# A change to a kernel

A Trainium2 kernel in raw Bass. Each change is traced through the code before it is run; then its result is given, and at the end why.

## The inputs

From the reference program:

~~~python
kernel_name = 'mk_adj_ffn_d1_adj_r2_e9e28b'
~~~

The reference program's inputs, by name, type and shape:

~~~text
x: float32 [4096, 128]
adj: int32 [4096, 4096]
L0_gnn_weight: float32 [256, 128]
L0_gnn_bias: float32 [128]
L0_ffn_Wr: float32 [128, 8]
L0_ffn_br: float32 [8]
L0_ffn_W1: float32 [8, 128, 256]
L0_ffn_b1: float32 [8, 256]
L0_ffn_W2: float32 [8, 256, 128]
L0_ffn_b2: float32 [8, 128]
L0_ffn_gamma: float32 [128]
L0_ffn_beta: float32 [128]
~~~

## The kernel

This version passes the check below. Parts that the changes do not touch are left out, as marked.

~~~python
import math
from contextlib import ExitStack
import concourse.bass as bass
from concourse import mybir
from concourse.alu_op_type import AluOpType as ALU
F32 = mybir.dt.float32
F32R = mybir.dt.float32r
F16 = mybir.dt.float16
I32 = mybir.dt.int32
U32 = mybir.dt.uint32
ACT = mybir.ActivationFunctionType
AX = mybir.AxisListType
def gnn_moe_kernel(nc, x, adj, gnn_weight, gnn_bias, Wr, br, W1, b1, W2, b2, gamma, beta, out):
    P = 128
    Q, L = 4, 32
    N, D = x.shape
    E, _, F = W1.shape
    T = N // P
    QS = N // Q
    NB = T // 2
    BR = QS // NB
    SPLIT = 4096.0
    EPS = 1e-5
    CAPACITY = float(math.ceil(N * 1.25 / E))
    TOPK = 2
    NC = F // P
    HC = TOPK * NC
    TC = 4
    NF = T // TC
    FW = TC * P
    PEEL = 5
    with ExitStack() as ctx:
        def sb(name, shape, dt=F32):
            return ctx.enter_context(nc.sbuf_tensor(name, shape, dt))
        def sem(name):
            return ctx.enter_context(nc.semaphore(name))
        adj_raw = [sb(f"adj_raw{s}", [P, Q, 2, QS], I32) for s in range(2)]
        adj_pair = sb("adj_pair", [P, Q, QS, 2], F16)
        adj_t = [sb(f"adj_t{s}", [P, Q, L, 2 * L], F16) for s in range(2)]
        deg_part = [sb(f"deg_part{s}", [P, Q, 2]) for s in range(2)]
        deg_spread = [sb(f"deg_spread{s}", [P, 2, Q, L // 2, 2]) for s in range(2)]
        xs_parts = sb("xs_parts", [P, T, 2, D], F16)
        x_res = sb("x_res", [P, T, D])
# ... lines 44 to 49 left out
        b1_all = sb("b1_all", [P, E * NC])
        wg = sb("wg", [P, 2, D])
# ... lines 52 to 60 left out
        neg_half = sb("neg_half", [P, 8])
# ... lines 62 to 68 left out
        mv2 = [sb(f"mv2_{s}", [P, 2, 2]) for s in range(2)]
        var2 = sb("var2", [P, 2])
        rstd2 = [sb(f"rstd2_{s}", [P, 2]) for s in range(2)]
        rdeg = sb("rdeg", [P, 2])
        agg_sb = sb("agg_sb", [P, 2 * P])
        xs_t = sb("xs_t", [P, 2 * P])
        col_sum = sb("col_sum", [P, NB])
        route = sb("route", [P, 24, E])
        top_idx = sb("top_idx", [P, 8], U32)
        b1_sel = sb("b1_sel", [P, TOPK, NC])
# ... lines 79 to 84 left out
        w1_all = free[:, 0:E * F]
        w2_all = free[:, E * F:E * F + E * NC * D].rearrange("p (k d) -> p k d", k=E * NC)
        b2_all = free[:, E * F + E * NC * D:E * F + E * NC * D + E * D]
        free1 = adj_raw[1][:, :, :, :].rearrange("p k e s -> p (k e s)").bitcast(F32)
        def slots(n):
            return [free1[:, (n + s) * FW:(n + s + 1) * FW].rearrange("p (t d) -> p t d", t=TC) for s in range(2)]
# ... lines 91 to 95 left out
        bank = [ctx.enter_context(nc.psum_tensor(f"bank{i}", [P, 512], F32)) for i in range(8)]
        p_agg = [bank[0], bank[1]]
        p_xst, p_xnt, p_nb, p_self, p_deg = bank[2], bank[3], bank[4], bank[5], bank[6]
        p_logit = bank[7]
        x_in = sem("x_in")
        weights_in = sem("weights_in")
        eps_set = sem("eps_set")
        late_in = sem("late_in")
        xn2_kept = sem("xn2_kept")
        adj_in = [[sem(f"adj_in{s}_{e}") for e in range(2)] for s in range(2)]
        consts_done = sem("consts_done")
# ... lines 107 to 112 left out
        low_done = sem("low_done")
        cast_done = sem("cast_done")
        turned = sem("turned")
        spread_done = sem("spread_done")
        agg_done = sem("agg_done")
        xst_done = sem("xst_done")
        agg_copied = sem("agg_copied")
        proj_done = sem("proj_done")
        self_added = sem("self_added")
        x2_done = sem("x2_done")
        bn2_done = sem("bn2_done")
        stats2_done = sem("stats2_done")
# ... lines 125 to 128 left out
        xnt_copied = sem("xnt_copied")
        xn_lo_done = sem("xn_lo_done")
        w1_ready = sem("w1_ready")
        beta_added = sem("beta_added")
        chain = sem("chain")
        wr_scaled = sem("wr_scaled")
        b1_turned = sem("b1_turned")
# ... lines 136 to 138 left out
        sel_done = sem("sel_done")
# ... lines 140 to 150 left out
        stored = [sem(f"stored{s}") for s in range(2)]
        x_q = x.rearrange("(q b a) f -> q a b f", q=Q, b=T, a=L)
        out_q = out.rearrange("(q b a) f -> q a b f", q=Q, b=T, a=L)
        adj_v = adj.rearrange("(k n c e) (q s) -> n e q c k s", k=Q, n=NB, c=L, e=2, q=Q)
        block = ctx.enter_context(nc.Block())
        def live(b):
            return not isinstance(b, int) or 0 <= b < NB
        def load_adj(eng, b, s, e, q):
            eng.dma_start(adj_raw[s][32 * q:32 * q + 32, :, e, :], adj_v[b, e, q]).then_inc(adj_in[s][e], 16)
        @block.sync
        def _(sp):
            for q in range(2):
                sp.dma_start(x_res[32 * q:32 * q + 32, :, :], x_q[q]).then_inc(x_in, 16)
            for s in range(2):
                for e in range(2):
                    for q in range(2):
                        load_adj(sp, s, s, e, q)
            with sp.Fori(2, NB - 1, 2) as b0:
                for s in range(2):
                    b = b0 + s
                    for e in range(2):
                        sp.wait_ge(cast_done, 8 * b - 12 + 4 * e)
                        for q in range(2):
                            load_adj(sp, b, s, e, q)
            for f in range(NF):
                sp.wait_ge(result_done, TC * (f + 1))
                for q in range(Q):
                    sp.dma_start(out_q[q][:, TC * f:TC * f + TC, :], result[f % 2][32 * q:32 * q + 32, :, :])\
                      .then_inc(stored[f % 2], 16)
            for s in range(2):
                sp.wait_ge(stored[s], 16 * Q * NF // 2)
        @block.scalar
        def _(act):
            for q in range(2, Q):
                act.dma_start(x_res[32 * q:32 * q + 32, :, :], x_q[q]).then_inc(x_in, 16)
            for s in range(2):
                for e in range(2):
                    for q in range(2, Q):
                        load_adj(act, s, s, e, q)
            for g in range(4):
                act.wait_ge(norm1_done, 8 * (g + 1))
                act.activation(xs_parts[:, 8 * g:8 * g + 8, 0, :], xs[:, 8 * g:8 * g + 8, :], ACT.Copy)\
                   .then_inc(high_done, 1)
            def refill(g, s, e, q):
                if e == 0 and live(g + 1) and (not isinstance(g, int) or g >= 1):
                    act.wait_ge(cast_done, 8 * g)
                    load_adj(act, g + 1, 1 - s, 1, q)
                if e == 1 and live(g + 2):
                    act.wait_ge(cast_done, 8 * g + 4)
                    load_adj(act, g + 2, s, 0, q)
            def step(g, s):
                if live(g):
                    if not isinstance(g, int) or g >= 2:
                        act.wait_ge(spread_done, 2 * g - 2)
                    for e in range(2):
                        act.wait_ge(adj_in[s][e], 32 * (g - s) + 64)
                        for k in range(Q):
                            if e == 0 and (not isinstance(g, int) or g >= 1):
                                act.wait_ge(turned, 4 * g - 3 + k)
                            act.activation(adj_pair[:, k, :, e], adj_raw[s][:, k, e, :], ACT.Copy,
                                           accum_out=deg_part[s][:, k, e:e + 1]).then_inc(cast_done, 1)
                            if k < 2:
                                refill(g, s, e, 2 + k)
                if live(g - 4):
                    b = g - 4
                    act.wait_ge(xnt_done, b + 1)
                    act.activation(xn_hi[:, bass.ds(b * 2 * P, 2 * P)], p_xnt[:, 0:2 * P], ACT.Copy,
                                   accum_out=col_sum[:, bass.ds(b, 1)]).then_inc(xnt_copied, 1)
                if live(g - 1):
                    b = g - 1
                    if not isinstance(b, int) or b >= 1:
                        act.wait_ge(proj_done, b)
                    act.wait_ge(agg_done, b + 1)
                    act.activation(agg_sb[:, :].rearrange("p (h k a) -> p k h a", h=2, k=Q),
                                   p_agg[1 - s][:, 0:2 * P].rearrange("p (k h a) -> p k h a", k=Q, h=2), ACT.Copy)\
                       .then_inc(agg_copied, 1)
                    act.wait_ge(xst_done, b + 1)
                    act.activation(xs_t[:, :], p_xst[:, 0:2 * P], ACT.Copy).then_inc(agg_copied, 1)
            for g in range(PEEL):
                step(g, g % 2)
            with act.Fori(PEEL, NB - 4, 2) as g0:
                for j in range(2):
                    step(g0 + j, (PEEL + j) % 2)
# ... lines 234 to 236 left out
            act.activation(route[:, 2, :], route[:, 0, :], ACT.Exp, bias=route[:, 1, 0:1],
                           accum_out=route[:, 3, 0:1]).then_inc(exp_done, 1)
            act.wait_ge(exp_asked, 2)
            act.activation(route[:, 10, :], route[:, 8, :], ACT.Exp, bias=route[:, 9, 0:1],
                           accum_out=route[:, 11, 0:1]).then_inc(exp_done, 1)
            act.wait_ge(exp_asked, 3)
            act.activation(route[:, 15, 0:TOPK], route[:, 13, 0:TOPK], ACT.Exp, bias=route[:, 14, 0:1],
                           accum_out=route[:, 16, 0:1]).then_inc(exp_done, 1)
            act.wait_ge(sel_done, 1)
            def gelus(f, s):
                for k in range(HC):
                    act.wait_ge(hid_mm_done, HC * f + k + 1)
                    if k == 0 and (not isinstance(f, int) or f >= 2):
                        act.wait_ge(y_mm_done, TC * f - TC)
                    act.activation(hid[s][k], bank[k][:, :], ACT.Gelu, bias=b1_sel[:, k // NC, k % NC:k % NC + 1])\
                       .then_inc(gelu_done, 1)
# ... lines 253 to 258 left out
        def _(pool):
# ... lines 260 to 268 left out
            pool.memset(ident[:, :], 0.0).then_inc(pool_step, 1)
            pool.memset(neg_half[:, :], -0.5).then_inc(pool_step, 1)
            pool.memset(eps_const[:, :], EPS).then_inc(eps_set, 1)
            pool.memset(split_const[:, :], SPLIT).then_inc(consts_done, 1)
            pool.wait_ge(pool_step, 2)
            pool.affine_select(out=ident[:, :], in_=ident[:, :], compare_op=ALU.not_equal, fill=1.0, base=0,
                               pattern=[[-1, P]], channel_multiplier=1).then_inc(consts_done, 1)
            pool.wait_ge(consts_done, 2)
            pool.tensor_copy(ident16[:, :], ident[:, :]).then_inc(consts_done, 1)
            pool.tensor_tensor(lane_mask[:, :], ident[:, 0:L], ident[:, L:2 * L], ALU.add).then_inc(pool_step, 1)
            for q in range(2, Q):
                pool.wait_ge(pool_step, q + 1)
# ... lines 281 to 283 left out
            for g in range(4):
                r = rstd1[:, 8 * g:8 * g + 8]
                pool.wait_ge(stats1_done, 8 * (g + 1))
                pool.tensor_scalar(r, mv1[:, 8 * g:8 * g + 8, 1], EPS, None, ALU.add).then_inc(pool_step, 1)
                pool.wait_ge(pool_step, 5 + 3 * g + 1)
                pool.tensor_tensor(r, r, neg_half[:, 0:8], ALU.pow).then_inc(pool_step, 1)
                pool.wait_ge(pool_step, 5 + 3 * g + 2)
                pool.tensor_scalar(r, r, SPLIT, None, ALU.mult).then_inc(pool_step, 1)
                pool.wait_ge(pool_step, 5 + 3 * g + 3)
                pool.engine_nop().then_inc(rstd1_done, 1)
            def step(g, s):
                if live(g - 3):
                    b = g - 3
                    pool.wait_ge(stats2_done, 2 * b + 2)
                    pool.tensor_tensor(var2[:, :], mv2[1 - s][:, :, 1], eps_const[:, 0:2], ALU.add).then_inc(var2_done, 1)
                    pool.wait_ge(var2_done, b + 1)
                    pool.tensor_tensor(rstd2[1 - s][:, :], var2[:, :], neg_half[:, 0:2], ALU.pow)\
                        .then_inc(rstd2_done, 1)
                if live(g):
                    pool.wait_ge(cast_done, 8 * g + 8)
                    if not isinstance(g, int) or g >= 2:
                        pool.wait_ge(proj_done, g - 1)
                    for h in range(2):
                        pool.tensor_tensor(
                            deg_spread[s][:, h, :, :, :],
                            lane_mask[:, 16 * h:16 * h + 16].unsqueeze(1).unsqueeze(3).broadcast_to([P, Q, 16, 2]),
                            deg_part[s][:, :, :].unsqueeze(2).broadcast_to([P, Q, 16, 2]), ALU.mult)\
                            .then_inc(spread_done, 1)
                if live(g - 3):
                    pool.wait_ge(norm2_done, 2 * b + 2)
                    pool.tensor_copy(xs[:, bass.ds(2 * b, 2), :], xn_stage[1 - s][:, :, :]).then_inc(xn2_kept, 1)
                    pool.tensor_tensor(x_res[:, bass.ds(2 * b, 2), :], x2_stage[1 - s][:, :, :], beta_all[:, :].unsqueeze(1).broadcast_to([P, 2, D]), ALU.add)\
                        .then_inc(beta_added, 1)
            pool.wait_ge(weights_in, 16 * 7)
            pool.wait_ge(eps_set, 1)
            pool.wait_ge(low_done, 4)
            for g in range(PEEL):
                step(g, g % 2)
            with pool.Fori(PEEL, NB - 2, 2) as g0:
                for j in range(2):
                    step(g0 + j, (PEEL + j) % 2)
            step(NB - 1, 1)
            pool.wait_ge(cast_done, 8 * (NB - 1))
            pool.dma_start(w1_all.rearrange("d (e f) -> d e f", e=E), W1.rearrange("e d f -> d e f"))\
                .then_inc(late_in, 16)
            pool.dma_start(w2_all, W2.rearrange("e (c f) d -> f (e c) d", c=NC)).then_inc(late_in, 16)
            pool.dma_start(b2_all, b2.rearrange("e d -> (e d)").partition_broadcast(P)).then_inc(late_in, 16)
            for g in range(NB, NB + 3):
                step(g, g % 2)
            def skips(f, s):
                pool.tensor_tensor(skip[s], xs[:, bass.ds(TC * f, TC), :],
                                   b2_sel[:, :].unsqueeze(1).broadcast_to([P, TC, D]), ALU.add)\
                    .then_inc(skip_done, 1)
            def rstds(f, s):
                pool.wait_ge(stats3_done, TC * (f + 1))
                pool.tensor_tensor(var3[s][:, :], mv3[s][:, :, 1], eps_const[:, :], ALU.add).then_inc(var3_done, 1)
                pool.wait_ge(var3_done, f + 1)
                pool.tensor_tensor(rstd3[s][:, :], var3[s][:, :], neg_half[:, 0:TC], ALU.pow)\
                    .then_inc(rstd3_done, 1)
            pool.wait_ge(sel_done, 1)
            pool.wait_ge(xn2_kept, NB)
            skips(0, 0)
            skips(1, 1)
# ... lines 347 to 354 left out
        def _(dve):
            dve.wait_ge(x_in, 16 * Q)
            for b0 in range(0, T, 4):
                for b in range(b0, b0 + 4):
                    dve.bn_stats(bn6[:, b, :], x_res[:, b, :]).then_inc(bn1_done, 1)
                for b in range(b0, b0 + 4):
                    dve.wait_ge(bn1_done, b + 1)
                    dve.bn_aggr(mv1[:, b, :], bn6[:, b, :]).then_inc(stats1_done, 1)
            for g in range(4):
                dve.wait_ge(rstd1_done, g + 1)
                for b in range(8 * g, 8 * g + 8):
                    dve.tensor_scalar(xs[:, b, :], x_res[:, b, :], mv1[:, b, 0:1], rstd1[:, b:b + 1],
                                      ALU.subtract, ALU.mult).then_inc(norm1_done, 1)
            for g in range(4):
                dve.wait_ge(high_done, g + 1)
                dve.wait_ge(norm1_done, 8 * (g + 1))
                dve.tensor_tensor(xs_parts[:, 8 * g:8 * g + 8, 1, :], xs[:, 8 * g:8 * g + 8, :],
                                  xs_parts[:, 8 * g:8 * g + 8, 0, :], ALU.subtract).then_inc(low_done, 1)
            def turn(g, s, k):
                dve.wait_ge(cast_done, 8 * g + 5 + k)
                dve.transpose(adj_t[s][:, k, :, :].rearrange("p b r -> p (b r)").bitcast(U32),
                              adj_pair[:, k, :, :].rearrange("p s e -> p (s e)").bitcast(U32)).then_inc(turned, 1)
            def residual_and_stats(b, s):
                dve.wait_ge(proj_done, b + 1)
                if not isinstance(b, int) or b >= 2:
                    dve.wait_ge(beta_added, b - 1)
                dve.scalar_tensor_tensor(x2_stage[s][:, :, :], p_self[:, 0:2 * P].rearrange("p (h d) -> p h d", h=2),
                                         1.0 / SPLIT, x_res[:, bass.ds(2 * b, 2), :], ALU.mult, ALU.add).then_inc(self_added, 1)
                dve.reciprocal(rdeg[:, :], p_deg[:, 0:2]).then_inc(self_added, 1)
                dve.wait_ge(self_added, 2 * b + 2)
                for h in range(2):
                    xh = x2_stage[s][:, h, :]
                    dve.scalar_tensor_tensor(xh, p_nb[:, h * P:h * P + P], rdeg[:, h:h + 1], xh,
                                             ALU.mult, ALU.add).then_inc(x2_done, 1)
                dve.wait_ge(x2_done, 2 * b + 2)
                for h in range(2):
                    dve.bn_stats(bn6b[:, h, :], x2_stage[s][:, h, :]).then_inc(bn2_done, 1)
            def aggregate_stats(s):
                for h in range(2):
                    dve.bn_aggr(mv2[s][:, h, :], bn6b[:, h, :]).then_inc(stats2_done, 1)
            def normalise(b, s):
                dve.wait_ge(rstd2_done, b + 1)
                dve.wait_ge(stats2_done, 2 * b + 2)
                if not isinstance(b, int) or b >= 2:
                    dve.wait_ge(xnt_done, b - 1)
                    dve.wait_ge(xn2_kept, b - 1)
                for h in range(2):
                    dve.tensor_scalar(xn_stage[s][:, h, :],
                                      x2_stage[s][:, h, :],
                                      mv2[s][:, h, 0:1], rstd2[s][:, h:h + 1],
                                      ALU.subtract, ALU.mult).then_inc(norm2_done, 1)
            def low_part(b):
                dve.wait_ge(xnt_copied, b + 1)
                cols = bass.ds(b * 2 * P, 2 * P)
                dve.tensor_tensor(xn_lo[:, cols], p_xnt[:, 0:2 * P], xn_hi[:, cols].bitcast(F32), ALU.subtract)\
                   .then_inc(xn_lo_done, 1)
            def step(g, s):
                if live(g - 3):
                    dve.wait_ge(bn2_done, 2 * g - 4)
                if live(g):
                    if not isinstance(g, int) or g >= 2:
                        dve.wait_ge(agg_done, g - 1)
                    turn(g, s, 0)
                if live(g - 3):
                    aggregate_stats(1 - s)
                if live(g):
                    turn(g, s, 1)
                    turn(g, s, 2)
                if live(g - 3):
                    normalise(g - 3, 1 - s)
                if live(g):
                    turn(g, s, 3)
                if live(g - 2):
                    residual_and_stats(g - 2, s)
                if live(g - 4):
                    low_part(g - 4)
            for g in range(PEEL):
                step(g, g % 2)
            with dve.Fori(PEEL, NB - 2, 2) as g0:
                for j in range(2):
                    step(g0 + j, (PEEL + j) % 2)
# ... lines 436 to 438 left out
            def link(ins):
                links[0] += 1
                ins.then_inc(chain, 1)
                dve.wait_ge(chain, links[0])
            def row(i, n=E):
                return route[:, i, 0:n]
            dve.wait_ge(weights_in, 16 * 7)
            dve.wait_ge(b1_turned, 1)
            link(dve.tensor_copy(b1_all[:, :], p_logit[:, P:P + E * NC]))
            dve.wait_ge(xnt_copied, NB)
            link(dve.reduce_sum(row(20, 1), col_sum[:, :], AX.X))
            dve.tensor_scalar(row(21), wr[:, :], row(20, 1), 1.0 / (N * SPLIT), ALU.mult, ALU.mult).then_inc(wr_scaled, 1)
            dve.wait_ge(logits_done, 1)
            link(dve.tensor_tensor(row(0), p_logit[:, 0:E], br_all[:, :], ALU.add))
            link(dve.reduce_max(row(17, 1), row(0), AX.X))
            dve.tensor_scalar(row(1, 1), row(17, 1), -1.0, None, ALU.mult).then_inc(exp_asked, 1)
            dve.wait_ge(exp_done, 1)
            link(dve.reciprocal(row(4, 1), row(3, 1)))
# ... lines 457 to 461 left out
            link(dve.reduce_max(row(17, 1), row(8), AX.X))
            dve.tensor_scalar(row(9, 1), row(17, 1), -1.0, None, ALU.mult).then_inc(exp_asked, 1)
            dve.wait_ge(exp_done, 2)
            link(dve.reciprocal(row(4, 1), row(11, 1)))
            link(dve.tensor_scalar(row(12), row(10), row(4, 1), None, ALU.mult))
            link(dve.max(row(13), row(12)))
            link(dve.max_index(top_idx[:, :], row(13), row(12)))
            dve.tensor_scalar(row(14, 1), row(13, 1), -1.0, None, ALU.mult).then_inc(exp_asked, 1)
            chosen = [dve.value_load(top_idx[0:1, k:k + 1], min_val=0, max_val=E - 1) for k in range(TOPK)]
            dve.wait_ge(late_in, 48)
            for k in range(TOPK):
                dve.tensor_copy(w1_hi[:, k * F:k * F + F], w1_all[:, bass.ds(chosen[k] * F, F)]).then_inc(w1_ready, 1)
            for k in range(TOPK):
                dve.wait_ge(w1_ready, k + 1)
                dve.tensor_tensor(w1_lo[:, k * F:k * F + F], w1_all[:, bass.ds(chosen[k] * F, F)],
                                  w1_hi[:, k * F:k * F + F].bitcast(F32), ALU.subtract).then_inc(w1_ready, 1)
            for k in range(TOPK):
                dve.tensor_copy(b1_sel[:, k, :], b1_all[:, bass.ds(chosen[k] * NC, NC)])
            dve.wait_ge(exp_done, 3)
            link(dve.reciprocal(row(4, 1), row(16, 1)))
            link(dve.tensor_scalar(row(19, TOPK), row(15, TOPK), row(4, 1), None, ALU.mult))
            for k in range(TOPK):
                dve.tensor_scalar(w2_sel[:, NC * k:NC * k + NC, :], w2_all[:, bass.ds(chosen[k] * NC, NC), :],
# ... lines 485 to 487 left out
            dve.scalar_tensor_tensor(b2_sel[:, :], b2_all[:, bass.ds(chosen[1] * D, D)], route[:, 19, 1:2],
                                     b2_sel[:, :], ALU.mult, ALU.add).then_inc(sel_done, 1)
            def add_up(f, s):
                dve.wait_ge(y_mm_done, TC * f + TC)
                dve.wait_ge(skip_done, f + 1)
                dve.tensor_tensor(ysum[s], bank[4 + s][:, :].rearrange("p (t d) -> p t d", t=TC), skip[s],
                                  ALU.add).then_inc(ysum_done, 1)
                dve.wait_ge(ysum_done, f + 1)
                for t in range(TC):
                    dve.bn_stats(bn6c[s][:, t, :], ysum[s][:, t, :]).then_inc(bn3_done, 1)
            def centre(f, s):
                for t in range(TC):
                    dve.bn_aggr(mv3[s][:, t, :], bn6c[s][:, t, :]).then_inc(stats3_done, 1)
                dve.wait_ge(stats3_done, TC * f + TC)
                for t in range(TC):
                    dve.scalar_tensor_tensor(centred[s][:, t, :], ysum[s][:, t, :], mv3[s][:, t, 0:1],
                                             gamma_all[:, :], ALU.subtract, ALU.mult).then_inc(centred_done, 1)
            def emit(f, s):
                dve.wait_ge(rstd3_done, f + 1)
                dve.wait_ge(centred_done, TC * f + TC)
                if not isinstance(f, int) or f >= 2:
                    dve.wait_ge(stored[s], 8 * Q * (f - s))
                for t in range(TC):
                    dve.scalar_tensor_tensor(result[s][:, t, :], centred[s][:, t, :], rstd3[s][:, t:t + 1],
                                             x_res[:, bass.ds(TC * f + t, 1), :].rearrange("p o d -> p (o d)"),
                                             ALU.mult, ALU.add).then_inc(result_done, 1)
            def pipelined(f, s):
                add_up(f, s)
                dve.wait_ge(bn3_done, TC * f + TC)
                emit(f - 1, 1 - s)
                centre(f, s)
            dve.wait_ge(beta_added, NB)
            add_up(0, 0)
            dve.wait_ge(bn3_done, TC)
# ... lines 522 to 530 left out
        def _(pe):
            pe.wait_ge(weights_in, 16 * 7)
            pe.wait_ge(consts_done, 3)
            pe.transpose(p_logit[:, P:P + E * NC], b1_rows[:, :], ident[0:E * NC, 0:E * NC]).then_inc(b1_turned, 1)
            def aggregate(g, s):
                pe.wait_ge(turned, 4 * g + 4)
                if not isinstance(g, int) or g >= 2:
                    pe.wait_ge(agg_copied, 2 * g - 2)
                for b in range(T):
                    if isinstance(g, int) and g == 0 and b % 8 == 0:
                        pe.wait_ge(low_done, b // 8 + 1)
                    for part in range(2):
                        mm = pe.matmul(p_agg[s][:, 0:2 * P].rearrange("p (k r) -> p k r", k=Q), xs_parts[:, b, part, :],
                                       adj_t[s][:, :, b, :], start=(b == 0 and part == 0),
                                       stop=(b == T - 1 and part == 1))
                mm.then_inc(agg_done, 1)
                if not isinstance(g, int) or g >= 1:
                    pe.wait_ge(agg_copied, 2 * g)
                for h in range(2):
                    for part in range(2):
                        mm = pe.matmul(p_xst[:, h * P:h * P + P],
                                       xs_parts[:, bass.ds(2 * g + h, 1), part, :].rearrange("p o d -> p (o d)"),
                                       ident16[:, :], start=(part == 0), stop=(part == 1))
                mm.then_inc(xst_done, 1)
            def project(b):
                pe.wait_ge(agg_copied, 2 * b + 2)
                if not isinstance(b, int) or b >= 1:
                    pe.wait_ge(x2_done, 2 * b)
                for h in range(2):
                    pe.matmul(p_nb[:, h * P:h * P + P], agg_sb[:, h * P:h * P + P], wg[:, 0, :], start=True, stop=True)
                for h in range(2):
                    pe.matmul(p_self[:, h * P:h * P + P], xs_t[:, h * P:h * P + P], wg[:, 1, :],
                              start=True, stop=False)
                    pe.matmul(p_self[:, h * P:h * P + P], split_const[0:1, :], bg_row[0:1, :],
                              start=False, stop=True)
                pe.wait_ge(spread_done, 2 * b + 2)
            def counts(b, s):
                for h in range(2):
                    mm = pe.matmul(p_deg[:, h:h + 1], deg_spread[s][:, h, :, :, :].rearrange("p k a e -> p (k a e)"),
                                   split_const[:, 0:1], start=True, stop=True)
                mm.then_inc(proj_done, 1)
            def turn_xn(b, s):
                pe.wait_ge(norm2_done, 2 * b + 2)
                if not isinstance(b, int) or b >= 1:
                    pe.wait_ge(xn_lo_done, b)
                for h in range(2):
                    mm = pe.transpose(p_xnt[:, h * P:h * P + P], xn_stage[s][:, h, :], ident[:, :])
                mm.then_inc(xnt_done, 1)
            def step(g, s):
                if live(g):
                    aggregate(g, s)
                if live(g - 1):
                    project(g - 1)
                    counts(g - 1, 1 - s)
                if live(g - 3):
                    turn_xn(g - 3, 1 - s)
            for g in range(PEEL):
                step(g, g % 2)
            with pe.Fori(PEEL, NB - 2, 2) as g0:
                for j in range(2):
                    step(g0 + j, (PEEL + j) % 2)
            for g in range(NB - 1, NB + 3):
                step(g, g % 2)
            pe.wait_ge(wr_scaled, 1)
            pe.matmul(p_logit[:, 0:E], split_const[:, :], route[:, 21, :], start=True, stop=True).then_inc(logits_done, 1)
            pe.wait_ge(w1_ready, 2 * TOPK)
            pe.wait_ge(xn_lo_done, NB)
            def hidden(f):
                for k in range(HC):
                    if not isinstance(f, int) or f >= 1:
                        pe.wait_ge(gelu_done, HC * f - HC + k + 1)
                    ks, cols = slice(k * P, k * P + P), bass.ds(f * FW, FW)
                    pe.matmul(bank[k][:, :], w1_hi[:, ks], xn_hi[:, cols], start=True, stop=False)
                    pe.matmul(bank[k][:, :], w1_hi[:, ks], xn_lo[:, cols], start=False, stop=False)
                    pe.matmul(bank[k][:, :], w1_lo[:, ks], xn_hi[:, cols], start=False, stop=True)\
                        .then_inc(hid_mm_done, 1)
            def combine(f, s):
                if not isinstance(f, int) or f >= 2:
                    pe.wait_ge(ysum_done, f - 1)
                pe.wait_ge(gelu_done, HC * f + HC)
                for t in range(TC):
                    for k in range(HC):
                        mm = pe.matmul(bank[4 + s][:, t * P:t * P + P], hid[s][k][:, t * P:t * P + P],
                                       w2_sel[:, k, :], start=(k == 0), stop=(k == HC - 1))
                    mm.then_inc(y_mm_done, 1)
            hidden(0)
            hidden(1)
            pe.wait_ge(sel_done, 1)
            combine(0, 0)
            hidden(2)
# ... lines 621 to 629 left out
_INS = ['x', 'adj', 'L0_gnn_weight', 'L0_gnn_bias', 'L0_ffn_Wr', 'L0_ffn_br', 'L0_ffn_W1', 'L0_ffn_b1',
        'L0_ffn_W2', 'L0_ffn_b2', 'L0_ffn_gamma', 'L0_ffn_beta']
_OUTS = [((4096, 128), 'float32')]
def kernel(**inputs):
# ... lines 634 to 639 left out
    for name in _INS:
        a = _np.ascontiguousarray(inputs[name])
        arrays[f"in_{name}_dram"] = a
        args.append(nc.dram_tensor(f"in_{name}_dram", a.shape, _mybir.dt.from_np(a.dtype), kind="ExternalInput").ap())
    for i, (shape, dtype) in enumerate(_OUTS):
        dt = _mybir.dt.from_np(_np.dtype(dtype))
        args.append(nc.dram_tensor(f"out_{i}_dram", shape, dt, kind="ExternalOutput").ap())
# ... lines 647 to 650 left out
~~~

## The check

Each version is built for the chip and then run in the instruction-level simulator with its race detector on. The run must end, and the outputs must be finite and agree with the reference within bounds. A version can fail by a data race, a semaphore race, a deadlock, NaN or inf, wrong values, a read of memory that it has not written, or a refusal by the build. The simulator fills memory that was never written with NaN and refuses most reads of bytes that still belong to an earlier tile.

## Change 1, to the kernel above

~~~diff
--- before.py
+++ after.py
@@ -28,6 +28,7 @@
     TC = 4
     NF = T // TC
     FW = TC * P
+    LAST = NB - 1
     PEEL = 5
     with ExitStack() as ctx:
         def sb(name, shape, dt=F32):
@@ -69,7 +70,7 @@
         mv2 = [sb(f"mv2_{s}", [P, 2, 2]) for s in range(2)]
         var2 = sb("var2", [P, 2])
         rstd2 = [sb(f"rstd2_{s}", [P, 2]) for s in range(2)]
-        rdeg = sb("rdeg", [P, 2])
+        rdeg = [sb(f"rdeg{s}", [P, 2]) for s in range(2)]
         agg_sb = sb("agg_sb", [P, 2 * P])
         xs_t = sb("xs_t", [P, 2 * P])
         col_sum = sb("col_sum", [P, NB])
@@ -100,6 +101,7 @@
         x_in = sem("x_in")
         weights_in = sem("weights_in")
         eps_set = sem("eps_set")
+        last_in = [sem(f"last_in{k}") for k in range(Q)]
         late_in = sem("late_in")
         xn2_kept = sem("xn2_kept")
         adj_in = [[sem(f"adj_in{s}_{e}") for e in range(2)] for s in range(2)]
@@ -117,7 +119,9 @@
         agg_done = sem("agg_done")
         xst_done = sem("xst_done")
         agg_copied = sem("agg_copied")
-        proj_done = sem("proj_done")
+        self_done = sem("self_done")
+        nb_done = sem("nb_done")
+        xst_copied = sem("xst_copied")
         self_added = sem("self_added")
         x2_done = sem("x2_done")
         bn2_done = sem("bn2_done")
@@ -129,6 +133,7 @@
         xnt_copied = sem("xnt_copied")
         xn_lo_done = sem("xn_lo_done")
         w1_ready = sem("w1_ready")
+        b1_ready = sem("b1_ready")
         beta_added = sem("beta_added")
         chain = sem("chain")
         wr_scaled = sem("wr_scaled")
@@ -151,12 +156,16 @@
         stored = [sem(f"stored{s}") for s in range(2)]
         x_q = x.rearrange("(q b a) f -> q a b f", q=Q, b=T, a=L)
         out_q = out.rearrange("(q b a) f -> q a b f", q=Q, b=T, a=L)
+        adj_last = adj.rearrange("(k n c e) (q s) -> n k q c e s", k=Q, n=NB, c=L, e=2, q=Q)[LAST]
         adj_v = adj.rearrange("(k n c e) (q s) -> n e q c k s", k=Q, n=NB, c=L, e=2, q=Q)
         block = ctx.enter_context(nc.Block())
         def live(b):
             return not isinstance(b, int) or 0 <= b < NB
         def load_adj(eng, b, s, e, q):
             eng.dma_start(adj_raw[s][32 * q:32 * q + 32, :, e, :], adj_v[b, e, q]).then_inc(adj_in[s][e], 16)
+        def load_last(eng, k, q):
+            eng.dma_start(adj_raw[LAST % 2][32 * q:32 * q + 32, k, :, :], adj_last[k, q])\
+                .then_inc(last_in[k], 16)
         @block.sync
         def _(sp):
             for q in range(2):
@@ -165,13 +174,24 @@
                 for e in range(2):
                     for q in range(2):
                         load_adj(sp, s, s, e, q)
-            with sp.Fori(2, NB - 1, 2) as b0:
-                for s in range(2):
-                    b = b0 + s
-                    for e in range(2):
-                        sp.wait_ge(cast_done, 8 * b - 12 + 4 * e)
-                        for q in range(2):
-                            load_adj(sp, b, s, e, q)
+            def refill(b, s):
+                for e in range(2):
+                    sp.wait_ge(cast_done, 8 * b - 12 + 4 * e)
+                    for q in range(2):
+                        load_adj(sp, b, s, e, q)
+            with sp.Fori(2, LAST - 2, 2) as b0:
+                refill(b0, 0)
+                refill(b0 + 1, 1)
+            refill(LAST - 1, 0)
+            for k in range(Q):
+                sp.wait_ge(cast_done, 8 * (LAST - 2) + 5 + k)
+                for q in range(2):
+                    load_last(sp, k, q)
+            sp.wait_ge(cast_done, 8 * LAST)
+            sp.dma_start(w1_all.rearrange("d (e f) -> d e f", e=E), W1.rearrange("e d f -> d e f"))\
+              .then_inc(late_in, 16)
+            sp.dma_start(w2_all, W2.rearrange("e (c f) d -> f (e c) d", c=NC)).then_inc(late_in, 16)
+            sp.dma_start(b2_all, b2.rearrange("e d -> (e d)").partition_broadcast(P)).then_inc(late_in, 16)
             for f in range(NF):
                 sp.wait_ge(result_done, TC * (f + 1))
                 for q in range(Q):
@@ -192,40 +212,68 @@
                 act.activation(xs_parts[:, 8 * g:8 * g + 8, 0, :], xs[:, 8 * g:8 * g + 8, :], ACT.Copy)\
                    .then_inc(high_done, 1)
             def refill(g, s, e, q):
-                if e == 0 and live(g + 1) and (not isinstance(g, int) or g >= 1):
+                if e == 0 and live(g + 1) and (not isinstance(g, int) or 1 <= g < LAST - 1):
                     act.wait_ge(cast_done, 8 * g)
                     load_adj(act, g + 1, 1 - s, 1, q)
-                if e == 1 and live(g + 2):
+                if e == 1 and live(g + 2) and (not isinstance(g, int) or g < LAST - 2):
                     act.wait_ge(cast_done, 8 * g + 4)
                     load_adj(act, g + 2, s, 0, q)
+            def cast(s, k, e):
+                act.activation(adj_pair[:, k, :, e], adj_raw[s][:, k, e, :], ACT.Copy,
+                               accum_out=deg_part[s][:, k, e:e + 1]).then_inc(cast_done, 1)
+            def copies(g, s):
+                if live(g - 1):
+                    b = g - 1
+                    act.wait_ge(xst_done, b + 1)
+                    if not isinstance(b, int) or b >= 1:
+                        act.wait_ge(self_done, b)
+                    act.activation(xs_t[:, :], p_xst[:, 0:2 * P], ACT.Copy).then_inc(xst_copied, 1)
+                if live(g - 2):
+                    b = g - 2
+                    act.wait_ge(agg_done, b + 1)
+                    if not isinstance(b, int) or b >= 1:
+                        act.wait_ge(nb_done, b)
+                    act.activation(agg_sb[:, :].rearrange("p (h k a) -> p k h a", h=2, k=Q),
+                                   p_agg[s][:, 0:2 * P]
+                                   .rearrange("p (k h a) -> p k h a", k=Q, h=2), ACT.Copy).then_inc(agg_copied, 1)
             def step(g, s):
                 if live(g):
                     if not isinstance(g, int) or g >= 2:
                         act.wait_ge(spread_done, 2 * g - 2)
+                if isinstance(g, int) and g == LAST:
+                    for k in range(Q):
+                        act.wait_ge(last_in[k], 16 * Q)
+                        act.wait_ge(turned, 4 * g - 3 + k)
+                        cast(s, k, 0)
+                        cast(s, k, 1)
+                        if k == 0:
+                            copies(g, s)
+                elif live(g):
                     for e in range(2):
                         act.wait_ge(adj_in[s][e], 32 * (g - s) + 64)
                         for k in range(Q):
                             if e == 0 and (not isinstance(g, int) or g >= 1):
                                 act.wait_ge(turned, 4 * g - 3 + k)
-                            act.activation(adj_pair[:, k, :, e], adj_raw[s][:, k, e, :], ACT.Copy,
-                                           accum_out=deg_part[s][:, k, e:e + 1]).then_inc(cast_done, 1)
+                            cast(s, k, e)
                             if k < 2:
                                 refill(g, s, e, 2 + k)
+                            if isinstance(g, int) and g == LAST - 2 and e == 1 and k >= 1:
+                                act.wait_ge(cast_done, 8 * g + 4 + k)
+                                load_last(act, k - 1, 2)
+                                load_last(act, k - 1, 3)
+                            if isinstance(g, int) and g == LAST - 1 and e == 0 and k == 0:
+                                act.wait_ge(cast_done, 8 * g)
+                                load_last(act, Q - 1, 2)
+                                load_last(act, Q - 1, 3)
+                        if e == 0:
+                            copies(g, s)
+                else:
+                    copies(g, s)
                 if live(g - 4):
                     b = g - 4
                     act.wait_ge(xnt_done, b + 1)
                     act.activation(xn_hi[:, bass.ds(b * 2 * P, 2 * P)], p_xnt[:, 0:2 * P], ACT.Copy,
                                    accum_out=col_sum[:, bass.ds(b, 1)]).then_inc(xnt_copied, 1)
-                if live(g - 1):
-                    b = g - 1
-                    if not isinstance(b, int) or b >= 1:
-                        act.wait_ge(proj_done, b)
-                    act.wait_ge(agg_done, b + 1)
-                    act.activation(agg_sb[:, :].rearrange("p (h k a) -> p k h a", h=2, k=Q),
-                                   p_agg[1 - s][:, 0:2 * P].rearrange("p (k h a) -> p k h a", k=Q, h=2), ACT.Copy)\
-                       .then_inc(agg_copied, 1)
-                    act.wait_ge(xst_done, b + 1)
-                    act.activation(xs_t[:, :], p_xst[:, 0:2 * P], ACT.Copy).then_inc(agg_copied, 1)
             for g in range(PEEL):
                 step(g, g % 2)
             with act.Fori(PEEL, NB - 4, 2) as g0:
@@ -242,7 +290,8 @@
             act.wait_ge(exp_asked, 3)
             act.activation(route[:, 15, 0:TOPK], route[:, 13, 0:TOPK], ACT.Exp, bias=route[:, 14, 0:1],
                            accum_out=route[:, 16, 0:1]).then_inc(exp_done, 1)
-            act.wait_ge(sel_done, 1)
+            act.activation(route[:, 22, 0:1], route[:, 15, 0:1], ACT.Gelu)
+            act.wait_ge(b1_ready, 2)
             def gelus(f, s):
                 for k in range(HC):
                     act.wait_ge(hid_mm_done, HC * f + k + 1)
@@ -302,7 +351,7 @@
                 if live(g):
                     pool.wait_ge(cast_done, 8 * g + 8)
                     if not isinstance(g, int) or g >= 2:
-                        pool.wait_ge(proj_done, g - 1)
+                        pool.wait_ge(self_done, g - 1)
                     for h in range(2):
                         pool.tensor_tensor(
                             deg_spread[s][:, h, :, :, :],
@@ -323,11 +372,6 @@
                 for j in range(2):
                     step(g0 + j, (PEEL + j) % 2)
             step(NB - 1, 1)
-            pool.wait_ge(cast_done, 8 * (NB - 1))
-            pool.dma_start(w1_all.rearrange("d (e f) -> d e f", e=E), W1.rearrange("e d f -> d e f"))\
-                .then_inc(late_in, 16)
-            pool.dma_start(w2_all, W2.rearrange("e (c f) d -> f (e c) d", c=NC)).then_inc(late_in, 16)
-            pool.dma_start(b2_all, b2.rearrange("e d -> (e d)").partition_broadcast(P)).then_inc(late_in, 16)
             for g in range(NB, NB + 3):
                 step(g, g % 2)
             def skips(f, s):
@@ -371,20 +415,23 @@
                 dve.tensor_tensor(xs_parts[:, 8 * g:8 * g + 8, 1, :], xs[:, 8 * g:8 * g + 8, :],
                                   xs_parts[:, 8 * g:8 * g + 8, 0, :], ALU.subtract).then_inc(low_done, 1)
             def turn(g, s, k):
-                dve.wait_ge(cast_done, 8 * g + 5 + k)
+                dve.wait_ge(cast_done, 8 * g + (2 * k + 2 if isinstance(g, int) and g == LAST else 5 + k))
                 dve.transpose(adj_t[s][:, k, :, :].rearrange("p b r -> p (b r)").bitcast(U32),
                               adj_pair[:, k, :, :].rearrange("p s e -> p (s e)").bitcast(U32)).then_inc(turned, 1)
-            def residual_and_stats(b, s):
-                dve.wait_ge(proj_done, b + 1)
+            def self_term(b, s):
+                dve.wait_ge(self_done, b + 1)
                 if not isinstance(b, int) or b >= 2:
                     dve.wait_ge(beta_added, b - 1)
                 dve.scalar_tensor_tensor(x2_stage[s][:, :, :], p_self[:, 0:2 * P].rearrange("p (h d) -> p h d", h=2),
-                                         1.0 / SPLIT, x_res[:, bass.ds(2 * b, 2), :], ALU.mult, ALU.add).then_inc(self_added, 1)
-                dve.reciprocal(rdeg[:, :], p_deg[:, 0:2]).then_inc(self_added, 1)
+                                         1.0 / SPLIT, x_res[:, bass.ds(2 * b, 2), :], ALU.mult, ALU.add)\
+                   .then_inc(self_added, 1)
+                dve.reciprocal(rdeg[s][:, :], p_deg[:, 0:2]).then_inc(self_added, 1)
+            def residual_and_stats(b, s):
+                dve.wait_ge(nb_done, b + 1)
                 dve.wait_ge(self_added, 2 * b + 2)
                 for h in range(2):
                     xh = x2_stage[s][:, h, :]
-                    dve.scalar_tensor_tensor(xh, p_nb[:, h * P:h * P + P], rdeg[:, h:h + 1], xh,
+                    dve.scalar_tensor_tensor(xh, p_nb[:, h * P:h * P + P], rdeg[s][:, h:h + 1], xh,
                                              ALU.mult, ALU.add).then_inc(x2_done, 1)
                 dve.wait_ge(x2_done, 2 * b + 2)
                 for h in range(2):
@@ -428,6 +475,8 @@
                     residual_and_stats(g - 2, s)
                 if live(g - 4):
                     low_part(g - 4)
+                if live(g - 1):
+                    self_term(g - 1, 1 - s)
             for g in range(PEEL):
                 step(g, g % 2)
             with dve.Fori(PEEL, NB - 2, 2) as g0:
@@ -471,12 +520,12 @@
             dve.wait_ge(late_in, 48)
             for k in range(TOPK):
                 dve.tensor_copy(w1_hi[:, k * F:k * F + F], w1_all[:, bass.ds(chosen[k] * F, F)]).then_inc(w1_ready, 1)
-            for k in range(TOPK):
-                dve.wait_ge(w1_ready, k + 1)
+                dve.wait_ge(w1_ready, 2 * k + 1)
                 dve.tensor_tensor(w1_lo[:, k * F:k * F + F], w1_all[:, bass.ds(chosen[k] * F, F)],
                                   w1_hi[:, k * F:k * F + F].bitcast(F32), ALU.subtract).then_inc(w1_ready, 1)
             for k in range(TOPK):
-                dve.tensor_copy(b1_sel[:, k, :], b1_all[:, bass.ds(chosen[k] * NC, NC)])
+                dve.tensor_copy(b1_sel[:, k, :], b1_all[:, bass.ds(chosen[k] * NC, NC)])\
+                   .then_inc(b1_ready, 1)
             dve.wait_ge(exp_done, 3)
             link(dve.reciprocal(row(4, 1), row(16, 1)))
             link(dve.tensor_scalar(row(19, TOPK), row(15, TOPK), row(4, 1), None, ALU.mult))
@@ -532,43 +581,46 @@
             pe.wait_ge(weights_in, 16 * 7)
             pe.wait_ge(consts_done, 3)
             pe.transpose(p_logit[:, P:P + E * NC], b1_rows[:, :], ident[0:E * NC, 0:E * NC]).then_inc(b1_turned, 1)
-            def aggregate(g, s):
-                pe.wait_ge(turned, 4 * g + 4)
-                if not isinstance(g, int) or g >= 2:
-                    pe.wait_ge(agg_copied, 2 * g - 2)
-                for b in range(T):
+            def aggregate(g, s, tiles, k0=0, k1=Q):
+                for b in tiles:
                     if isinstance(g, int) and g == 0 and b % 8 == 0:
                         pe.wait_ge(low_done, b // 8 + 1)
                     for part in range(2):
-                        mm = pe.matmul(p_agg[s][:, 0:2 * P].rearrange("p (k r) -> p k r", k=Q), xs_parts[:, b, part, :],
-                                       adj_t[s][:, :, b, :], start=(b == 0 and part == 0),
-                                       stop=(b == T - 1 and part == 1))
-                mm.then_inc(agg_done, 1)
+                        mm = pe.matmul(p_agg[s][:, 2 * L * k0:2 * L * k1].rearrange("p (k r) -> p k r", k=k1 - k0),
+                                       xs_parts[:, b, part, :], adj_t[s][:, k0:k1, b, :],
+                                       start=(b == 0 and part == 0), stop=(b == T - 1 and part == 1))
+                return mm
+            def turn_xs(g):
                 if not isinstance(g, int) or g >= 1:
-                    pe.wait_ge(agg_copied, 2 * g)
+                    pe.wait_ge(xst_copied, g)
                 for h in range(2):
                     for part in range(2):
                         mm = pe.matmul(p_xst[:, h * P:h * P + P],
                                        xs_parts[:, bass.ds(2 * g + h, 1), part, :].rearrange("p o d -> p (o d)"),
                                        ident16[:, :], start=(part == 0), stop=(part == 1))
                 mm.then_inc(xst_done, 1)
-            def project(b):
-                pe.wait_ge(agg_copied, 2 * b + 2)
-                if not isinstance(b, int) or b >= 1:
-                    pe.wait_ge(x2_done, 2 * b)
-                for h in range(2):
-                    pe.matmul(p_nb[:, h * P:h * P + P], agg_sb[:, h * P:h * P + P], wg[:, 0, :], start=True, stop=True)
+            def own_part(g, s):
+                pe.wait_ge(xst_copied, g + 1)
+                if not isinstance(g, int) or g >= 1:
+                    pe.wait_ge(self_added, 2 * g)
                 for h in range(2):
                     pe.matmul(p_self[:, h * P:h * P + P], xs_t[:, h * P:h * P + P], wg[:, 1, :],
                               start=True, stop=False)
                     pe.matmul(p_self[:, h * P:h * P + P], split_const[0:1, :], bg_row[0:1, :],
                               start=False, stop=True)
-                pe.wait_ge(spread_done, 2 * b + 2)
-            def counts(b, s):
+                pe.wait_ge(spread_done, 2 * g + 2)
                 for h in range(2):
                     mm = pe.matmul(p_deg[:, h:h + 1], deg_spread[s][:, h, :, :, :].rearrange("p k a e -> p (k a e)"),
                                    split_const[:, 0:1], start=True, stop=True)
-                mm.then_inc(proj_done, 1)
+                mm.then_inc(self_done, 1)
+            def neighbour_part(b):
+                pe.wait_ge(agg_copied, b + 1)
+                if not isinstance(b, int) or b >= 1:
+                    pe.wait_ge(x2_done, 2 * b)
+                for h in range(2):
+                    mm = pe.matmul(p_nb[:, h * P:h * P + P], agg_sb[:, h * P:h * P + P], wg[:, 0, :],
+                                   start=True, stop=True)
+                mm.then_inc(nb_done, 1)
             def turn_xn(b, s):
                 pe.wait_ge(norm2_done, 2 * b + 2)
                 if not isinstance(b, int) or b >= 1:
@@ -577,19 +629,35 @@
                     mm = pe.transpose(p_xnt[:, h * P:h * P + P], xn_stage[s][:, h, :], ident[:, :])
                 mm.then_inc(xnt_done, 1)
             def step(g, s):
+                last = isinstance(g, int) and g == LAST
                 if live(g):
-                    aggregate(g, s)
+                    turn_xs(g)
+                    pe.wait_ge(turned, 4 * g + (2 if last else 4))
+                    if not isinstance(g, int) or g >= 2:
+                        pe.wait_ge(agg_copied, g - 1)
+                    if last:
+                        aggregate(g, s, range(T), 0, 2)
+                    else:
+                        aggregate(g, s, range(T // 2))
                 if live(g - 1):
-                    project(g - 1)
-                    counts(g - 1, 1 - s)
+                    neighbour_part(g - 1)
                 if live(g - 3):
                     turn_xn(g - 3, 1 - s)
+                if live(g):
+                    if last:
+                        pe.wait_ge(turned, 4 * g + 4)
+                        aggregate(g, s, range(T), 2, 4).then_inc(agg_done, 1)
+                    else:
+                        own_part(g, s)
+                        aggregate(g, s, range(T // 2, T)).then_inc(agg_done, 1)
+                    if last:
+                        own_part(g, s)
             for g in range(PEEL):
                 step(g, g % 2)
             with pe.Fori(PEEL, NB - 2, 2) as g0:
                 for j in range(2):
                     step(g0 + j, (PEEL + j) % 2)
-            for g in range(NB - 1, NB + 3):
+            for g in range(LAST, NB + 3):
                 step(g, g % 2)
             pe.wait_ge(wr_scaled, 1)
             pe.matmul(p_logit[:, 0:E], split_const[:, :], route[:, 21, :], start=True, stop=True).then_inc(logits_done, 1)
~~~

### Trace

1. Hunks in order.
 - LAST = NB-1 = 15 (N=4096, T=32, NB=16). `rdeg` becomes two slots.
 - New semaphores: `last_in[k]`, `self_done`, `nb_done`, `xst_copied`, `b1_ready`. `proj_done` goes.
 - `adj_last` and `load_last` load block 15 per k into adj_raw[1].
 - SP: refills to block 14, then `load_last`, then the three `late_in` loads, which leave Pool.
 - ACT: refill bounds, `cast`, `copies` (xs_t for b=g-1, agg_sb for b=g-2), k-major casts at 15, a Gelu on route rows 15 and 22, and `b1_ready` in place of `sel_done`.
 - Pool: spread waits `self_done`.
 - DVE: `turn` count for block 15, `self_term` split off, w1 order, `b1_ready` increments.
 - PE: `aggregate` split, `turn_xs` moved to the front of the step, `own_part` and `neighbour_part` split (banks 0 to 2 and 4 to 6).

2. Shapes of the last load. `adj_last[k, q]` is [c=32, e=2, s=1024]. The destination `adj_raw[LAST % 2][32 * q:32 * q + 32, k, :, :]` is [32, 2, 1024], I32 on both sides with no cast. `last_in[k]` receives two DMAs from SP and two from ACT, 64 in all, which equals `16 * Q`. The wait takes the full count, as the Trainium skill's DMA page requires.

3. Could block 15 overwrite adj_raw[1] before block 13 is cast? Block 13's cast (k, e=1) brings `cast_done` to 8*13+5+k. SP waits exactly 109+k. ACT, after cast k of e=1, waits 108+k and loads k-1, whose cast count is 108+k. For k=3 it waits 112 in step 14. These agree.

4. Refill coverage. SP's loop takes b0 = 2..12, giving blocks 2 to 13, then `refill(LAST - 1, 0)` gives 14. On ACT, g=12 loads block 14's e=0, g=13 loads 14's e=1, and `g < LAST - 2` stops a normal load of block 15. `adj_in[0][e]` reaches 512 at block 14, and the wait is 32*14+64 = 512. The late loads wait for 120, when block 14 has been cast. Lines 79-84 and 234-236 are left out. The ACT tail loop is therefore unseen.

5. Casts of block 15. The order is k-major, so the cast count for (k, both e) is 120+2k+2, and `turn` waits `8 * g + 2k + 2`. Other blocks keep 8g+5+k. The pair buffer is protected by `turned` 4g-3+k. Closed.

6. Is there a cycle among PE, ACT and DVE? At a middle g=8, PE `neighbour_part(7)` needs `agg_copied` 8, given by ACT `copies(9)` after the e=0 casts of 9. Those need `turned` up to 36, from DVE step 8. `copies(9)` needs `xst_done` 9 (`turn_xs(8)`, already issued), `self_done` 8 (PE step 7), `agg_done` 8 (step 7) and `nb_done` 7 (step 7). `own_part(8)` needs `self_added` 16, from `self_term(7)` in DVE step 8, whose `self_done` 8 is in PE step 7. At g=15, `own_part(15)` needs `xst_copied` 16 from `copies(16)`, which follows the last casts and needs `self_done` 15 from step 14. No cycle appears.

7. Slots of the split DVE work. `self_term(b)` writes x2_stage[b%2] after `beta_added` b-1, meaning Pool has finished b-2, itself after `norm2_done` for b-2. `rdeg[s]` is rewritten two blocks later, after `x2_done` for the earlier reader was awaited. PE overwrites p_self and p_deg only after `self_added` 2g, and p_nb after `x2_done` 2b. The banks are separate, so no collision arises.

8. PSUM in the last aggregate. Columns 0..127 of p_agg[1] run as a full group, then columns 128..255 start in the same bank. The Trainium skill's PSUM page says a starting matmul clears bits, not data. The first group is finished, so its sums stay. Closed by the sequential order of the two calls.

9. Who writes `xs_parts` before the moved `turn_xs` reads it? ACT writes part 0 (`high_done`), DVE writes part 1 (`low_done`), eight tiles at a time. In the old code the x transpose followed all of `aggregate(0)`, which contained `pe.wait_ge(low_done, b // 8 + 1)` at b = 0, 8, 16, 24. In the new `step(0, 0)` the first call is `turn_xs(g)`. With g=0 its condition `g >= 1` skips the only wait it has. It then issues matmuls reading `xs_parts[:, bass.ds(2 * g + h, 1), part, :]`, tiles 0 and 1, both parts.

10. Does an earlier PE wait imply `low_done`? PE has passed only `weights_in` 112 and `consts_done` 3 (memsets, identity and its fp16 copy). Neither increment depends on the normalisation visible here: consts come from Pool before `stats1_done`, and weights from input DMAs. `pe.wait_ge(turned, 4 * g + 4)` and the first `low_done` wait come after `turn_xs(0)`. The printed PE code has no gap between the b1 transpose and the step loop. So nothing orders the read after ACT's and DVE's writes.

11. What happens in time? The writes need x loaded, 32 bn_stats and aggregates, Pool's power, DVE normalisation and ACT's copy. PE needs a few weight loads and constants. The read most likely comes first and sees unwritten bytes. Later ACT and DVE write those bytes with no wait on PE. This is an unordered pair on xs_parts. From g=1 the read is safe: all of `aggregate(0)`'s low_done waits precede it in PE's order.

12. The Gelu preload. `act.activation(route[:, 22, 0:1], route[:, 15, 0:1], ACT.Gelu)` directly follows the Exp that writes row 15, with no `exp_done` 3 wait on ACT. The Trainium skill's VectorE page measured stale same-engine reads, including a ScalarE accumulator result used by the next op. This is a second unguarded read-after-write, reached only late. Its result goes to row 22, which no printed line reads.

13. Remaining places. `w1_ready` values 2k+1 follow the new copy/subtract order, and the total of 4 matches PE's wait. `b1_ready` 2 covers both b1_sel copies. The three late DMAs appear as plain same-dtype copies, and `late_in` 48 still matches.

14. Forecast. The lost low_done ordering in front of `turn_xs(0)` is met first and holds on every schedule. The row-15 read comes much later. The unordered read of xs_parts against ACT's and DVE's writes should be reported as a data race. The same read could instead be seen as unwritten data or NaN.

Verdict before the run: it fails with a data race (chance of passing: 4 in 100).

### Result

The version read memory that it had not written, or went out of bounds.

~~~text
RuntimeError: Attempt to read data for sbuf tensor xs_parts (id: 15) accessed memory that's uninitialized
~~~

## Trying a fix

Steps 9 and 10 found it: `xs_parts` in the message is what `turn_xs(0)` reads before any `low_done` wait. Count 1 suffices for tiles 0 and 1, both parts. Step 12's unguarded read of route row 15 needs `exp_done` 3 and is mended too.

~~~diff
--- before.py
+++ after.py
@@ -291,4 +291,5 @@
             act.activation(route[:, 15, 0:TOPK], route[:, 13, 0:TOPK], ACT.Exp, bias=route[:, 14, 0:1],
                            accum_out=route[:, 16, 0:1]).then_inc(exp_done, 1)
+            act.wait_ge(exp_done, 3)
             act.activation(route[:, 22, 0:1], route[:, 15, 0:1], ACT.Gelu)
             act.wait_ge(b1_ready, 2)
@@ -592,4 +593,6 @@
                 return mm
             def turn_xs(g):
+                if isinstance(g, int) and g == 0:
+                    pe.wait_ge(low_done, 1)
                 if not isinstance(g, int) or g >= 1:
                     pe.wait_ge(xst_copied, g)
~~~

The first `low_done` increment follows DVE's wait on `high_done`, so both parts of tiles 0 to 7 are written before `turn_xs(0)` reads two of them. Neither producer waits on PE there, so no cycle arises. The third Exp supplies `exp_done` 3 before the Gelu. The remaining risk is a fault later in the reordered pipeline or in left-out lines; the printed counts for the slots and for block 15 agree, so a pass is likely. Chance of passing: 86 in 100.

The patched version passed the check.

The pass confirms that one `low_done` count orders `turn_xs(0)` after the writes of the tiles it reads; the patched version was not run on a chip. The patch cures the fault and gives up only a start that could not have been correct. The same wait could stand before the call in `step`. The `exp_done` wait was not tested alone, and it holds the Gelu until the third Exp has completed.

## Why change 1 failed

The deciding rule is in the code and the message: a read on another engine must be ordered after its writer's completion, by a wait or by a chain of waits. The Trainium skill's architecture page says that engines synchronise only through semaphores. Before the change the same matmuls stood after the loop of `aggregate(0)`, whose `pe.wait_ge(low_done, b // 8 + 1)` ran first. On a chip, PE could transpose stale bytes into `p_xst`, from where they would pass through ACT's copy in `xs_t` to `p_self` for block 0 (not run).

The trace in hindsight. Steps 9 and 10 reached the cause; step 14 chose the wrong class: "should be reported as a data race". Step 11 had already said that the read "sees unwritten bytes". The check states that it fails a read of unwritten memory, and this read comes before either write, so it is refused before a conflicting pair can be completed. Which access comes first is a matter of timing, and comparing PE's two early waits with the long chain behind `low_done` makes the read the likely first one.

Step 12's missing wait is in the code, but no run shows whether the check would refuse it: the failing run stopped at `xs_parts`, and the patched version guards the read with a wait.

To carry over. When a block is moved ahead of a loop on the same engine, list the waits inside that loop which covered its first trip, and check the g = 0 branch. If the unguarded read is a matmul's read of an SBUF tensor, as here, and runs before its first writer, expect a report of unwritten memory rather than a race.
